# A change to a kernel

A Trainium2 kernel in raw Bass. Each change is traced through the code before it is run; then its result is given, and at the end why.

## The inputs

From the reference program:

~~~python
kernel_name = 'mk_early_fusion_d1_tok_img1024_r4_230333'
~~~

The reference program's inputs, by name, type and shape:

~~~text
x: float32 [64, 3, 96, 96]
txt: float32 [64, 32, 256]
L0_tok_W_lin: float32 [256, 768]
L0_tok_b_lin: float32 [256]
L0_tok_class_token: float32 [1, 1, 256]
L0_tok_position_embeddings: float32 [1, 37, 256]
L0_attn_W_dq: float32 [256, 64]
L0_attn_W_uq: float32 [64, 256]
L0_attn_q_ln_g: float32 [64]
L0_attn_q_ln_b: float32 [64]
L0_attn_W_dkv: float32 [256, 64]
L0_attn_W_ukv: float32 [64, 512]
L0_attn_kv_ln_g: float32 [64]
L0_attn_kv_ln_b: float32 [64]
L0_attn_W_o: float32 [256, 256]
L0_ffn_w12: float32 [8, 1024, 256]
L0_ffn_w3: float32 [8, 256, 512]
L0_ffn_gate_w: float32 [8, 256]
~~~

## The kernel

This version passes the check below. Parts that the changes do not touch are left out, as marked.

~~~python
import concourse.bass as bass
from concourse import mybir
from contextlib import ExitStack
P = 128
BATCH, IMG, TXT = 64, 36, 32
S = 1 + IMG + TXT
TOKENS = BATCH * S
D = 256
F = 768
FK = F // P
DK = D // P
IMG_TOKENS = BATCH * IMG
IMG_TILES = IMG_TOKENS // P
HEADS, DH = 16, 16
GROUPS = 4
UNITS = HEADS // GROUPS
PROJ = D // 4
E = 8
# ... lines 19 to 21 left out
TILES = (TOKENS * TOP - E) // P + E
# ... lines 23 to 27 left out
MASKED = -1e30
def build(nc, patches, txt, w_lin, base_rows, pos, w_down, gamma, beta, w_uq, w_ukv, w_o, w12, w3, gate, out):
# ... lines 30 to 33 left out
    AX = mybir.AxisListType
# ... lines 35 to 37 left out
    with ctx:
# ... lines 39 to 46 left out
        W12 = sb(ctx, "W12", [P, E * DK * 2 * HID])
        W3 = sb(ctx, "W3", [P, E * HK * D])
        rows = sb(ctx, "rows", [S, BATCH, REC])
        scores_all = sb(ctx, "scores_all", [S, BATCH, E])
        ident = sb(ctx, "ident", [P, P])
        weights_in = sem("weights_in")
        consts_ready = sem("consts_ready")
        embed_and_block(nc, ctx, sb, ps, sem, locals())
        route_and_experts(nc, ctx, sb, ps, sem, locals())
def after(eng, semaphore, value):
    if not (isinstance(value, int) and value <= 0):
        eng.wait_ge(semaphore, value)
# ... lines 59 to 67 left out
def embed(nc, sb, ps, sem, env):
    ALU, ACT = env["ALU"], env["ACT"]
    patches, out, emb_rows, slot_rows = env["patches"], env["out"], env["emb_rows"], env["slot_rows"]
    W12, W3, ident, weights_in, consts_ready = (env[n] for n in ("W12", "W3", "ident", "weights_in", "consts_ready"))
    base_sb, pos_sb, w_down_sb, gamma_sb, beta_sb = (env[n] for n in ("base_sb", "pos_sb", "w_down_sb", "gamma_sb", "beta_sb"))
    w_qk, w_v, w_o_sb, gate_sb, minus_half, zero_rows = (env[n] for n in ("w_qk", "w_v", "w_o_sb", "gate_sb", "minus_half", "zero_rows"))
    h_in, v_sb, small_in, pads_cleared = (env[n] for n in ("h_in", "v_sb", "small_in", "pads_cleared"))
    with ExitStack() as ctx:
# ... lines 76 to 87 left out
        def _(sp):
            sp.dma_start(w_lin_sb[:, :, :], env["w_lin"].rearrange("(k p) d -> p k d", p=P)).then_inc(w_lin_in, 16)
            for t in range(IMG_TILES):
# ... lines 91 to 95 left out
                if t == 0:
                    sp.dma_start(base_sb[:, :], env["base_rows"]).then_inc(small_in, 16)
                    sp.dma_start(pos_sb[:, :], env["pos"]).then_inc(small_in, 16)
                    sp.dma_start(w_down_sb[:, :, :],
# ... lines 100 to 103 left out
                    spread = w_qk[:, :, :].rearrange("p u (g d) -> p (u g) d", g=GROUPS)
                    sp.dma_start(spread[0:PROJ, :, 0:DH],
                                 env["w_uq"].rearrange("p (h d) -> p h d", d=DH)).then_inc(small_in, 16)
                    sp.dma_start(spread[PROJ:P, :, 0:DH],
                                 env["w_ukv"][:, 0:D].rearrange("p (h d) -> p h d", d=DH)).then_inc(small_in, 16)
# ... lines 109 to 116 left out
        def _(pool):
            pool.memset(w_qk[:, :, :], 0.0).then_inc(zeros_made, 1)
            pool.memset(zero_rows[:, :], 0.0).then_inc(zeros_made, 1)
            pool.memset(minus_half[:, :], -0.5).then_inc(consts_ready, 1)
            for n in range(2):
                pool.memset(v_sb[n][:, :, :], 1.0).then_inc(consts_ready, 1)
            pool.memset(ident[:, :], 0.0).then_inc(consts_ready, 1)
            pool.wait_ge(consts_ready, 4)
            pool.affine_select(out=ident[:, :], in_=ident[:, :], compare_op=ALU.not_equal, fill=1.0, base=0,
                               pattern=[[-1, P]], channel_multiplier=1).then_inc(consts_ready, 1)
            pool.wait_ge(zeros_made, 2)
            for t in range(0, TILES, 4):
                pool.dma_start(slot_rows[t * P:(t + 4) * P, :].rearrange("(n p) c -> p n c", p=P),
                               zero_rows[:, :].unsqueeze(1).to_broadcast([P, 4, REC])).then_inc(pads_cleared, 16)
            pool.dma_start(out[TOKENS:OUT_ROWS, :], zero_rows[:, 0:D]).then_inc(pads_cleared, 16)
        @block.scalar
        def _(act):
            for e in range(E):
                act.dma_start(W12[:, e * DK * 2 * HID:(e + 1) * DK * 2 * HID].rearrange("p (k h) -> p k h", k=DK),
# ... lines 136 to 138 left out
            for t in range(IMG_TILES):
# ... lines 140 to 142 left out
                act.activation(emb_sb[t % 2][:, :], ps_emb[t % 2], ACT.Copy).then_inc(emb_copied, 1)
# ... lines 144 to 146 left out
        def _(pe):
            pe.wait_ge(consts_ready, 5)
            pe.wait_ge(w_lin_in, 16)
            for t in range(IMG_TILES):
# ... lines 151 to 153 left out
                for k in range(FK):
                    mm = pe.matmul(ps_emb[t % 2], patch_sb[t % 2][:, k, :], w_lin_sb[:, k, :],
                                   start=(k == 0), stop=(k == FK - 1))
                mm.then_inc(emb_mm, 1)
def embed_and_block(nc, outer, sb, ps, sem, env):
    fp32, ALU, ACT, AX = env["fp32"], env["ALU"], env["ACT"], env["AX"]
    patches, txt, out = env["patches"], env["txt"], env["out"]
    emb_rows, slot_rows = env["emb_rows"], env["slot_rows"]
    W12, W3, rows, scores_all, ident = (env[n] for n in ("W12", "W3", "rows", "scores_all", "ident"))
    weights_in, consts_ready = env["weights_in"], env["consts_ready"]
    ctx = ExitStack()
    with ctx:
        base_sb = sb(ctx, "base_sb", [1 + IMG, D])
        pos_sb = sb(ctx, "pos_sb", [1 + IMG, D])
        w_down_sb = sb(ctx, "w_down_sb", [P, DK, P])
        gamma_sb = sb(ctx, "gamma_sb", [P, 1])
        beta_sb = sb(ctx, "beta_sb", [P, 1])
        w_qk = sb(ctx, "w_qk", [P, UNITS, P])
        w_v = sb(ctx, "w_v", [P, D])
        w_o_sb = sb(ctx, "w_o_sb", [P, DK, D])
        gate_sb = sb(ctx, "gate_sb", [P, DK, E])
        minus_half = sb(ctx, "minus_half", [S, 2])
        zero_rows = sb(ctx, "zero_rows", [P, REC])
        small_in = sem("small_in")
        pads_cleared = sem("pads_cleared")
        h_in = [sb(ctx, f"h_in{n}", [S, D]) for n in range(2)]
        v_sb = [sb(ctx, f"v_sb{n}", [S, HEADS, DH + 1]) for n in range(2)]
        embed(nc, sb, ps, sem, {**env, **locals()})
        stats1 = sb(ctx, "stats1", [S, 6])
        mv1 = sb(ctx, "mv1", [S, 2])
        rstd1 = sb(ctx, "rstd1", [S, 1])
        xn = sb(ctx, "xn", [S, D])
        xn_t = sb(ctx, "xn_t", [P, DK, S])
        stats_c = sb(ctx, "stats_c", [S, 2, 6])
        mv_c = sb(ctx, "mv_c", [S, 2, 2])
        rstd_c = sb(ctx, "rstd_c", [S, 2])
        cn = sb(ctx, "cn", [S, P])
        c_t = [sb(ctx, f"c_t{n}", [P, S]) for n in range(2)]
        q_t = sb(ctx, "q_t", [P, UNITS, S])
        k_t = sb(ctx, "k_t", [P, UNITS, S])
        probs = [sb(ctx, f"probs{n}", [S, HEADS, S]) for n in range(2)]
        zeros_out = sb(ctx, "zeros_out", [S, HEADS, S])
        row_max = sb(ctx, "row_max", [S, HEADS])
        p_t = [sb(ctx, f"p_t{n}", [S, UNITS * S]) for n in range(2)]
        inv_sum = sb(ctx, "inv_sum", [S, HEADS])
        o_norm = sb(ctx, "o_norm", [S, HEADS, DH])
        o_t = sb(ctx, "o_t", [P, DK, S])
        h_out = [sb(ctx, f"h_out{n}", [S, D]) for n in range(2)]
        stats2 = sb(ctx, "stats2", [S, 6])
        mv2 = sb(ctx, "mv2", [S, 2])
        rstd2 = sb(ctx, "rstd2", [S, 1])
        xn2 = sb(ctx, "xn2", [S, D])
        xn2_t = sb(ctx, "xn2_t", [P, DK, S])
        ps_scores = ps(ctx, "ps_scores", [P, GROUPS, 512])
        ps_pt = [ps(ctx, f"ps_pt{n}", [P, 512]) for n in range(2)]
        ps_in = ps(ctx, "ps_in", [P, 512])
        ps_out = ps(ctx, "ps_out", [P, 512])
        ps_xt = ps_in[:, 0:DK * S].rearrange("p (k s) -> p k s", k=DK)
        ps_down = ps_in[0:S, 144:144 + P]
        ps_ct = ps_in[:, 280:280 + S]
# ... lines 214 to 221 stand in the diff
        h_kept = sem("h_kept")
        stats1_done, mv1_done, rstd1_done = sem("stats1_done"), sem("mv1_done"), sem("rstd1_done")
        xn_ready = sem("xn_ready")
        xt_done, xt_copied = sem("xt_done"), sem("xt_copied")
        down_done = sem("down_done")
        stats_c_done, mv_c_done, rstd_c_done = sem("stats_c_done"), sem("mv_c_done"), sem("rstd_c_done")
        cn_ready = sem("cn_ready")
        ct_done, ct_copied = sem("ct_done"), sem("ct_copied")
        qk_done, qk_copied = sem("qk_done"), sem("qk_copied")
        v_done, v_copied = sem("v_done"), sem("v_copied")
        scores_done, scores_copied = sem("scores_done"), sem("scores_copied")
        causal_done = sem("causal_done")
        zero_marked, zero_masked, max_done, shifted, exp_done = (
            sem("zero_marked"), sem("zero_masked"), sem("max_done"), sem("shifted"), sem("exp_done"))
        pt_done, pt_copied, pv_unit = sem("pt_done"), sem("pt_copied"), sem("pv_unit")
        inv_done, o_ready = sem("inv_done"), sem("o_ready")
        ot_done, ot_copied, wo_done = sem("ot_done"), sem("ot_copied"), sem("wo_done")
        h_out_ready = sem("h_out_ready")
        h_stored = [sem(f"h_stored{n}") for n in range(2)]
        stats2_done, mv2_done, rstd2_done = sem("stats2_done"), sem("mv2_done"), sem("rstd2_done")
        aggr1, aggr2, aggr_c = sem("aggr1"), sem("aggr2"), sem("aggr_c")
# ... lines 243 to 249 stand in the diff
        def _(sp):
            def load(b, par):
                after(sp, xn_ready, b - 1)
                after(sp, h_kept, b - 1)
                if isinstance(b, int):
                    img, text = emb_rows[b * IMG:(b + 1) * IMG, :], txt[b * TXT:(b + 1) * TXT, :]
                else:
                    img, text = emb_rows[bass.ds(b * IMG, IMG), :], txt[bass.ds(b * TXT, TXT), :]
                sp.dma_start(h_in[par][0:1, :], zero_rows[0:1, 0:D]).then_inc(loaded[par], 16)
                sp.dma_start(h_in[par][1:1 + IMG, :], img).then_inc(loaded[par], 16)
                sp.dma_start(h_in[par][1 + IMG:S, :], text).then_inc(loaded[par], 16)
            def store(b, par):
                sp.wait_ge(h_out_ready, b + 1)
                dst = out[b * S:(b + 1) * S, :] if isinstance(b, int) else out[bass.ds(b * S, S), :]
                sp.dma_start(dst, h_out[par][:, :]).then_inc(h_stored[par], 16)
            def body(s, par, active):
                if active(0):
                    load(s, par)
                if active(4):
                    store(s - 4, par)
            peeled = run_steps(sp, body, HEAD, END, BATCH)
            for s in range(END, ALL):
                peeled(s, BATCH)
            for n in range(2):
                sp.wait_ge(h_stored[n], 16 * (BATCH // 2))
            sp.wait_ge(pads_cleared, 16 * (TILES // 4 + 1))
        @block.gpsimd
        def _(pool):
            masked = pool.to_reg(MASKED)
            def body(s, par, active):
                if active(0):
                    pool.wait_ge(mv1_done, s + 1)
                    after(pool, xn_ready, s)
# ... lines 283 to 288 stand in the diff
                    pool.tensor_tensor(rstd2[:, :], mv2[:, 1:2], minus_half[:, 0:1], ALU.pow).then_inc(rstd2_done, 1)
                if active(0):
                    pool.wait_ge(mv_c_done, s + 1)
                    after(pool, cn_ready, s)
                    pool.tensor_tensor(rstd_c[:, :], mv_c[:, :, 1], minus_half[:, :], ALU.pow).then_inc(rstd_c_done, 1)
# ... lines 294 to 305 stand in the diff
            for s in range(END, ALL):
                peeled(s, BATCH)
# ... lines 308 to 321 stand in the diff
                                   ACT.Copy).then_inc(qk_copied, 1)
                if active(2):
                    act.wait_ge(v_done, s - 1)
# ... lines 325 to 358 stand in the diff
                        mm = pe.transpose(ps_ot[:, k, :],
                                          o_norm[:, k * (P // DH):(k + 1) * (P // DH), :].rearrange("p h d -> p (h d)"),
                                          ident[0:S, 0:S])
                    mm.then_inc(ot_done, 1)
                if active(0):
                    pe.wait_ge(xn_ready, s + 1)
                    after(pe, ct_copied, s)
# ... lines 366 to 376 stand in the diff
                    ct = c_t[1 - par]
                    for u in range(UNITS):
                        pe.matmul(ps_scores[:, 0, u * S:(u + 1) * S], w_qk[0:PROJ, u, :], ct[0:PROJ, :],
                                  start=True, stop=True)
# ... lines 381 to 445 stand in the diff
        @block.vector
        def _(dve):
            dve.wait_ge(small_in, 16 * SMALL)
            dve.tensor_tensor(base_sb[:, :], base_sb[:, :], pos_sb[:, :], ALU.add).then_inc(base_ready, 1)
            dve.wait_ge(base_ready, 1)
            def body(s, par, active):
# ... lines 452 to 481 stand in the diff
                                      ALU.mult).then_inc(xn_ready, 1)
                if active(4):
                    b = s - 4
                    dve.wait_ge(wo_done, b + 1)
                    after(dve, h_stored[par], 16 * (b // 2) if isinstance(b, int) else (b - par) * 8)
                    hs = (rows[:, b, 0:D] if isinstance(b, int)
                          else rows[:, bass.ds(b, 1), 0:D].rearrange("p a d -> p (a d)"))
                    dve.tensor_tensor(h_out[par][:, :], ps_wo, hs, ALU.add).then_inc(h_out_ready, 1)
                    dve.wait_ge(h_out_ready, b + 1)
# ... lines 491 to 498 stand in the diff
                    dve.tensor_scalar(mv2[:, 1:2], mv2[:, 1:2], EPS, None, ALU.add).then_inc(mv2_done, 1)
                if active(0):
                    dve.wait_ge(down_done, s + 1)
                    for n in range(2):
                        stat = dve.bn_stats(stats_c[:, n, :], ps_down[:, n * PROJ:(n + 1) * PROJ])
# ... lines 504 to 525 stand in the diff
                    for n in range(2):
                        last = dve.tensor_scalar(cn[:, n * PROJ:(n + 1) * PROJ],
# ... lines 528 to 535 stand in the diff
                    dve.tensor_copy(dst, ps_gate).then_inc(gate_copied, 1)
            peeled = run_steps(dve, body, HEAD, END, BATCH)
            for s in range(END, ALL):
                peeled(s, BATCH)
def route_and_experts(nc, outer, sb, ps, sem, env):
    fp32, i32, ALU, ACT, AX = env["fp32"], env["i32"], env["ALU"], env["ACT"], env["AX"]
    out, slot_rows = env["out"], env["slot_rows"]
    W12, W3, rows, scores_all, ident = (env[n] for n in ("W12", "W3", "rows", "scores_all", "ident"))
    weights_in = env["weights_in"]
    ctx = ExitStack()
    with ctx:
        tie_rank = sb(ctx, "tie_rank", [S, E])
        before = sb(ctx, "before", [S, S])
        ones = sb(ctx, "ones", [S, S])
        iota_i = sb(ctx, "iota_i", [P, P], i32)
        token_i = sb(ctx, "token_i", [S, BATCH], i32)
        first = [sb(ctx, f"first{n}", [S, BATCH, E]) for n in range(TOP)]
        work = sb(ctx, "work", [S, BATCH, E])
        work2 = sb(ctx, "work2", [S, BATCH, E])
        rest = sb(ctx, "rest", [S, BATCH, E])
        top = [sb(ctx, f"top{n}", [S, BATCH]) for n in range(TOP)]
        small = sb(ctx, "small", [S, BATCH])
        both = sb(ctx, "both", [S, BATCH, E])
        running = sb(ctx, "running", [S, BATCH, E])
        count_i = sb(ctx, "count_i", [S, E], i32)
        tiles_f = sb(ctx, "tiles_f", [S, E])
        tile_end = sb(ctx, "tile_end", [S, E])
        tile_start = sb(ctx, "tile_start", [S, E])
        slot_f = sb(ctx, "slot_f", [S, TOP, BATCH])
        slot_i = sb(ctx, "slot_i", [S, TOP, BATCH], i32)
        tile_no = sb(ctx, "tile_no", [1, TILES])
        tile_expert = sb(ctx, "tile_expert", [1, TILES])
        tile_expert_i = sb(ctx, "tile_expert_i", [1, TILES], i32)
        trash_row = sb(ctx, "trash_row", [P, 1])
        my_slot = [sb(ctx, f"my_slot{n}", [P, 1]) for n in range(2)]
        x_in = [sb(ctx, f"x_in{n}", [P, REC]) for n in range(2)]
        x_t = [sb(ctx, f"x_t{n}", [P, DK, P]) for n in range(2)]
        gated = sb(ctx, "gated", [P, HID])
        hidden = [sb(ctx, f"hidden{n}", [P, HID]) for n in range(2)]
        hidden_t = [sb(ctx, f"hidden_t{n}", [P, HK, P]) for n in range(1)]
# ... lines 576 to 581 left out
        ps_xt = ps(ctx, "ps_xt_moe", [P, DK, P])
# ... lines 583 to 594 left out
        xt_done, xt_copied = sem("moe_xt_done"), sem("moe_xt_copied")
# ... lines 596 to 602 left out
        HEAD, END, ALL = 4, TILES, TILES + 2
        block = ctx.enter_context(nc.Block())
        @block.gpsimd
        def _(pool):
            pool.iota(token_i[:, :], pattern=[[S, BATCH]], base=1, channel_multiplier=1).then_inc(made, 1)
            pool.iota(iota_i[:, 0:E], pattern=[[-1, E]], base=E, channel_multiplier=0).then_inc(made, 1)
            pool.iota(iota_i[:, E:E + TILES], pattern=[[1, TILES]], base=0, channel_multiplier=0).then_inc(made, 1)
            pool.iota(iota_i[:, P - 1:P], pattern=[[0, 1]], base=0, channel_multiplier=1).then_inc(made, 1)
            pool.memset(ones[:, :], 1.0).then_inc(made, 1)
            pool.wait_ge(made, 5)
            pool.affine_select(out=before[:, :], in_=ones[:, :], compare_op=ALU.is_gt, fill=0.0, base=0,
                               pattern=[[1, S]], channel_multiplier=-1).then_inc(made, 1)
            pool.wait_ge(slots_ready, 1)
            for b in range(BATCH):
# ... lines 617 to 620 left out
            last_row = pool.to_reg(OUT_ROWS - 1)
            def body(s, par, active):
                if active(2):
                    t = s - 2
                    added = 16 * t if isinstance(t, int) else pool.to_reg(t * 16)
                    done = t + 1 if isinstance(t, int) else pool.to_reg(t + 1)
                    pool.wait_ge(slots_ready, 1)
                    after(pool, y_added, added)
                    pool.wait_ge(y_ready, done)
                    pool.wait_ge(dest_known, done)
                    pool.indirect_dma_start(
                        out=out[:, :], out_offset=bass.IndirectOffsetOnAxis(ap=dest[par][:, 0:1], axis=0),
                        in_=y_sb[par][:, :], in_offset=None, bounds_check=last_row,
                        compute_op=ALU.add).then_inc(y_added, 16)
            peeled = run_steps(pool, body, HEAD, END, TILES)
            for s in range(END, ALL):
# ... lines 637 to 639 left out
        def _(sp):
            sp.wait_ge(scattered, 16 * BATCH * TOP)
            def body(s, par, active):
                if active(0):
                    after(sp, xt_done, s - 1)
                    after(sp, dest_known, s - 1)
                    after(sp, weight_known, s - 1)
                    src = slot_rows[s * P:(s + 1) * P, :] if isinstance(s, int) else slot_rows[bass.ds(s * P, P), :]
                    sp.dma_start(x_in[par][:, :], src).then_inc(x_loaded[par], 16)
            peeled = run_steps(sp, body, HEAD, END, TILES)
        @block.vector
        def _(dve):
# ... lines 652 to 656 left out
            def per_expert(ap):
                return ap.unsqueeze(2).to_broadcast([S, BATCH, E])
            dve.wait_ge(made, 6)
            link(dve.tensor_copy(tie_rank[:, :], iota_i[0:S, 0:E]))
            link(dve.tensor_copy(tile_no[:, :], iota_i[0:1, E:E + TILES]))
            link(dve.tensor_scalar(trash_row[:, :], iota_i[:, P - 1:P], float(TOKENS + 1), None, ALU.add))
            for n in range(2):
                link(dve.tensor_scalar(my_slot[n][:, :], iota_i[:, P - 1:P], float(n * P), None, ALU.add))
            ranks = tie_rank[:, :].unsqueeze(1).to_broadcast([S, BATCH, E])
            scores = scores_all
            for n in range(TOP):
                link(dve.tensor_reduce(top[n][:, :], scores[:, :, :], AX.X, ALU.max))
                link(dve.tensor_tensor(work[:, :, :], scores[:, :, :], per_expert(top[n][:, :]), ALU.is_equal))
                link(dve.tensor_tensor(work[:, :, :], work[:, :, :], ranks, ALU.mult))
                link(dve.tensor_reduce(small[:, :], work[:, :, :], AX.X, ALU.max))
                link(dve.tensor_tensor(first[n][:, :, :], work[:, :, :], per_expert(small[:, :]), ALU.is_equal))
                if n == 0:
                    link(dve.scalar_tensor_tensor(rest[:, :, :], first[0][:, :, :], MASKED, scores_all[:, :, :],
                                                  ALU.mult, ALU.add))
                    scores = rest
            dve.tensor_tensor(both[:, :, :], first[0][:, :, :], first[1][:, :, :], ALU.add).then_inc(both_ready, 1)
            dve.tensor_tensor(small[:, :], top[1][:, :], top[0][:, :], ALU.subtract).then_inc(gap_ready, 1)
            dve.wait_ge(gap_exp, 1)
            link(dve.tensor_scalar(top[0][:, :], small[:, :], 1.0, None, ALU.add))
            link(dve.reciprocal(top[1][:, :], top[0][:, :]))
            link(dve.tensor_copy(rows[:, :, REC_P1], top[1][:, :]))
            link(dve.tensor_tensor(rows[:, :, REC_P2], top[1][:, :], small[:, :], ALU.mult))
            link(dve.tensor_copy(rows[:, :, REC_ID], token_i[:, :]))
            dve.wait_ge(prefix_done, 1)
            link(dve.tensor_copy(work[:, :, :], ps_total.rearrange("p (b e) -> p b e", e=E)))
            for e in range(E):
                link(dve.tensor_tensor_scan(running[:, :, e], work[:, :, e], work[:, :, e], 0.0, ALU.bypass, ALU.add)
                     if False else dve.tensor_tensor_scan(running[:, :, e], ones[:, 0:BATCH], work[:, :, e], 0.0,
                                                          ALU.mult, ALU.add))
            link(dve.tensor_scalar(count_i[:, :], running[:, BATCH - 1, :], float(P - 1), None, ALU.add))
            link(dve.tensor_scalar(count_i[:, :], count_i[:, :], P.bit_length() - 1, None, ALU.arith_shift_right))
            link(dve.tensor_copy(tiles_f[:, :], count_i[:, :]))
            link(dve.tensor_tensor_scan(tile_end[:, :], ones[:, 0:E], tiles_f[:, :], 0.0, ALU.mult, ALU.add))
            link(dve.tensor_tensor(tile_start[:, :], tile_end[:, :], tiles_f[:, :], ALU.subtract))
            link(dve.tensor_scalar(tiles_f[:, :], tile_start[:, :], float(P), None, ALU.mult))
            link(dve.tensor_tensor(work2[:, :, :], running[:, :, :], work[:, :, :], ALU.subtract))
            link(dve.tensor_tensor(work2[:, :, :], work2[:, :, :], ps_prefix.rearrange("p (b e) -> p b e", e=E), ALU.add))
            link(dve.tensor_tensor(work2[:, :, :], work2[:, :, :],
                                   tiles_f[:, :].unsqueeze(1).to_broadcast([S, BATCH, E]), ALU.add))
            for n in range(TOP):
                link(dve.tensor_tensor(work[:, :, :], work2[:, :, :], first[n][:, :, :], ALU.mult))
                link(dve.tensor_reduce(slot_f[:, n, :], work[:, :, :], AX.X, ALU.add))
            link(dve.tensor_copy(rows[:, :, REC_SLOT], slot_f[:, 0, :]))
            dve.tensor_copy(slot_i[:, :, :], slot_f[:, :, :]).then_inc(slots_ready, 1)
            link(dve.tensor_scalar(tile_expert[:, :], tile_no[:, :], tile_start[0:1, 1:2], None, ALU.is_ge))
            for e in range(2, E):
                link(dve.scalar_tensor_tensor(tile_expert[:, :], tile_no[:, :], tile_start[0:1, e:e + 1],
                                              tile_expert[:, :], ALU.is_ge, ALU.add))
            dve.tensor_copy(tile_expert_i[:, :], tile_expert[:, :]).then_inc(tile_expert_ready, 1)
            def body(s, par, active):
                if active(1):
                    t = s - 1
                    x, mine = x_in[1 - par], my_slot[1 - par]
                    dve.wait_ge(x_loaded[1 - par], 16 * (t // 2 + 1) if isinstance(t, int) else (t - (1 - par) + 2) * 8)
                    after(dve, slot_moved, t - 1)
                    after(dve, weight_known, t)
                    after(dve, dest_known, t)
                    dve.tensor_scalar(is_first[:, :], x[:, REC_SLOT:REC_SLOT + 1], mine[:, 0:1], None,
                                      ALU.is_equal).then_inc(first_known, 1)
                    dve.wait_ge(first_known, t + 1)
                    dve.tensor_scalar(second_p[:, :], is_first[:, :], 0.0, x[:, REC_P2:REC_P2 + 1], ALU.is_equal,
                                      ALU.mult).then_inc(second_known, 1)
                    dve.tensor_scalar(pad_row[:, :], x[:, REC_ID:REC_ID + 1], 0.0, trash_row[:, 0:1], ALU.is_equal,
                                      ALU.mult).then_inc(pad_known, 1)
                    dve.tensor_scalar(mine[:, :], mine[:, :], float(2 * P), None, ALU.add).then_inc(slot_moved, 1)
                    dve.wait_ge(second_known, t + 1)
                    dve.scalar_tensor_tensor(weight[1 - par][:, :], is_first[:, :], x[:, REC_P1:REC_P1 + 1],
                                             second_p[:, :], ALU.mult, ALU.add).then_inc(weight_known, 1)
                    dve.wait_ge(pad_known, t + 1)
                    after(dve, y_added, 16 * (t - 1) if isinstance(t, int) else (t - 1) * 16)
                    dve.scalar_tensor_tensor(dest[1 - par][:, :], pad_row[:, :], -1.0, x[:, REC_ID:REC_ID + 1],
                                             ALU.add, ALU.add).then_inc(dest_known, 1)
                if active(2):
# ... lines 735 to 737 left out
                    after(dve, y_added, 16 * (t - 1) if isinstance(t, int) else (t - 1) * 16)
                    dve.tensor_scalar(y_sb[par][:, :], ps_y[:, 0:D], weight[par][:, 0:1], None,
                                      ALU.mult).then_inc(y_ready, 1)
                if active(1):
                    t = s - 1
                    dve.wait_ge(silu_done, t + 1)
                    after(dve, ht_done, t - 1)
                    dve.tensor_tensor(hidden[1 - par][:, :], gated[:, :], ps_h[1 - par][:, 1, :],
                                      ALU.mult).then_inc(hidden_ready, 1)
            peeled = run_steps(dve, body, HEAD, END, TILES)
            for s in range(END, ALL):
                peeled(s, TILES)
        @block.scalar
        def _(act):
            act.wait_ge(gap_ready, 1)
            act.activation(small[:, :], small[:, :], ACT.Exp).then_inc(gap_exp, 1)
            def body(s, par, active):
                if active(0):
                    act.wait_ge(xt_done, s + 1)
                    after(act, h_done, s - 1)
                    act.activation(x_t[par][:, :, :], ps_xt[:, :, :], ACT.Copy).then_inc(xt_copied, 1)
                if active(2):
                    act.wait_ge(ht_done, s - 1)
                    act.activation(hidden_t[0][:, :, :], ps_ht[:, :, :], ACT.Copy).then_inc(ht_copied, 1)
                if active(1):
                    act.wait_ge(h_done, s)
                    after(act, hidden_ready, s - 1)
                    act.activation(gated[:, :], ps_h[1 - par][:, 0, :], ACT.Silu).then_inc(silu_done, 1)
            peeled = run_steps(act, body, HEAD, END, TILES)
            for s in range(END, ALL):
                peeled(s, TILES)
        @block.tensor
        def _(pe):
# ... lines 771 to 777 left out
            pe.wait_ge(weights_in, 16 * 2 * E)
            def body(s, par, active):
                if active(0):
                    pe.wait_ge(x_loaded[par], 16 * (s // 2 + 1) if isinstance(s, int) else (s - par + 2) * 8)
                    after(pe, xt_copied, s)
                    for k in range(DK):
                        mm = pe.transpose(ps_xt[:, k, :], x_in[par][:, k * P:(k + 1) * P], ident[:, :])
                    mm.then_inc(xt_done, 1)
                if active(2):
                    pe.wait_ge(hidden_ready, s - 1)
                    for c in range(HK):
                        mm = pe.transpose(ps_ht[:, c, :], hidden[par][:, c * P:(c + 1) * P], ident[:, :])
                    mm.then_inc(ht_done, 1)
                if active(1):
                    t = s - 1
                    e = expert_of(t)
                    pe.wait_ge(xt_copied, t + 1)
                    after(pe, hidden_ready, t - 1)
                    for half in range(2):
                        for k in range(DK):
                            mm = pe.matmul(ps_h[1 - par][:, half, :], x_t[1 - par][:, k, :],
                                           W12[:, bass.ds(e * (DK * 2 * HID) + (k * 2 + half) * HID, HID)],
                                           start=(k == 0), stop=(k == DK - 1))
                    mm.then_inc(h_done, 1)
                if active(2):
# ... lines 803 to 805 left out
                    after(pe, y_ready, t)
                    for c in range(HK):
                        mm = pe.matmul(ps_y[:, 0:D], hidden_t[0][:, c, :],
                                       W3[:, bass.ds(e * (HK * D) + c * D, D)],
                                       start=(c == 0), stop=(c == HK - 1))
                    mm.then_inc(y_done, 1)
            def expert_of(t):
                at = tile_expert_i[0:1, t:t + 1] if isinstance(t, int) else tile_expert_i[0:1, bass.ds(t, 1)]
                return pe.value_load(at, min_val=0, max_val=E - 1)
            peeled = run_steps(pe, body, HEAD, END, TILES)
            for s in range(END, ALL):
# ... lines 817 to 850 left out
~~~

## The check

Each version is built for the chip and then run in the instruction-level simulator with its race detector on. The run must end, and the outputs must be finite and agree with the reference within bounds. A version can fail by a data race, a semaphore race, a deadlock, NaN or inf, wrong values, a read of memory that it has not written, or a refusal by the build. The simulator fills memory that was never written with NaN and refuses most reads of bytes that still belong to an earlier tile.

## Change 1, to the kernel above

~~~diff
--- before.py
+++ after.py
@@ -214,8 +214,8 @@
         ps_o = ps_out[0:S, 0:HEADS * (DH + 1)].rearrange("p (h d) -> p h d", h=HEADS)
         ps_ot = ps_out[:, 0:DK * S].rearrange("p (k s) -> p k s", k=DK)
         ps_wo = ps_out[0:S, 144:144 + D]
-        ps_x2t = ps_out[:, 0:DK * S].rearrange("p (k s) -> p k s", k=DK)
-        ps_gate = ps_out[0:S, 144:144 + E]
+        ps_x2t = ps_scores[:, 3, 0:DK * S].rearrange("p (k s) -> p k s", k=DK)
+        ps_gate = ps_scores[0:S, 3, 144:144 + E]
         base_ready = sem("base_ready")
         loaded = [sem(f"loaded{n}") for n in range(2)]
         h_ready = sem("h_ready")
@@ -243,7 +243,7 @@
         xn2_ready, row_kept = sem("xn2_ready"), sem("row_kept")
         x2t_done, x2t_copied, gate_done, gate_copied = (
             sem("x2t_done"), sem("x2t_copied"), sem("gate_done"), sem("gate_copied"))
-        HEAD, END, ALL = 6, BATCH, BATCH + 4
+        HEAD, END, ALL = 8, BATCH, BATCH + 5
         SMALL = 10
         block = ctx.enter_context(nc.Block())
         @block.sync
@@ -283,6 +283,13 @@
                     pool.tensor_tensor(rstd1[:, :], mv1[:, 1:2], minus_half[:, 0:1], ALU.pow).then_inc(rstd1_done, 1)
                     pool.wait_ge(h_ready, s + 1)
                     pool.tensor_copy(batch_rows(s), h_in[par][:, :].unsqueeze(1)).then_inc(h_kept, 1)
+                if active(2):
+                    copied = s - 1 if isinstance(s, int) else pool.to_reg(s - 1)
+                    pool.wait_ge(consts_ready, 5)
+                    pool.wait_ge(scores_copied, copied)
+                    pr = probs[par]
+                    pool.affine_select(out=pr[:, :, :], in_=pr[:, :, :], compare_op=ALU.is_ge, fill=masked, base=0,
+                                       pattern=[[0, HEADS], [-1, S]], channel_multiplier=1).then_inc(causal_done, 1)
                 if active(4):
                     pool.wait_ge(mv2_done, s - 3)
                     after(pool, xn2_ready, s - 4)
@@ -294,12 +301,6 @@
                 if active(4):
                     pool.wait_ge(xn2_ready, s - 3)
                     pool.tensor_copy(batch_rows(s - 4), xn2[:, :].unsqueeze(1)).then_inc(row_kept, 1)
-                if active(1):
-                    pool.wait_ge(consts_ready, 5)
-                    pool.wait_ge(scores_copied, s)
-                    pr = probs[1 - par]
-                    pool.affine_select(out=pr[:, :, :], in_=pr[:, :, :], compare_op=ALU.is_ge, fill=masked, base=0,
-                                       pattern=[[0, HEADS], [-1, S]], channel_multiplier=1).then_inc(causal_done, 1)
             def batch_rows(b):
                 return rows[:, b:b + 1, 0:D] if isinstance(b, int) else rows[:, bass.ds(b, 1), 0:D]
             peeled = run_steps(pool, body, HEAD, END, BATCH)
@@ -308,14 +309,34 @@
         @block.scalar
         def _(act):
             def body(s, par, active):
+                if active(2):
+                    act.wait_ge(scores_done, s - 1)
+                    after(act, pt_done, (s - 3) * UNITS)
+                    act.activation(probs[par][:, :, :].rearrange("p (g u) s -> p g (u s)", g=GROUPS),
+                                   ps_scores[0:S, :, 0:UNITS * S], ACT.Copy).then_inc(scores_copied, 1)
                 if active(4):
                     act.wait_ge(ot_done, s - 3)
                     act.activation(o_t[:, :, :], ps_ot, ACT.Copy).then_inc(ot_copied, 1)
                 if active(0):
                     act.wait_ge(xt_done, s + 1)
                     act.activation(xn_t[:, :, :], ps_xt, ACT.Copy).then_inc(xt_copied, 1)
+                def copy_turned(u):
+                    n = (s - 3) * UNITS + u
+                    act.wait_ge(pt_done, n + 1)
+                    after(act, pv_unit, n - 1)
+                    act.activation(p_t[u % 2][:, :], ps_pt[u % 2][0:S, 0:UNITS * S], ACT.Copy).then_inc(pt_copied, 1)
+                if active(3):
+                    copy_turned(0)
+                    copy_turned(1)
+                if active(5):
+                    act.wait_ge(x2t_done, s - 4)
+                    act.activation(xn2_t[:, :, :], ps_x2t, ACT.Copy).then_inc(x2t_copied, 1)
+                if active(3):
+                    copy_turned(2)
+                    copy_turned(3)
                 if active(1):
                     act.wait_ge(qk_done, s)
+                    after(act, scores_done, s - 1)
                     act.activation(q_t[:, :, :], ps_scores[:, 0, 0:UNITS * S].rearrange("p (u s) -> p u s", u=UNITS),
                                    ACT.Copy)
                     act.activation(k_t[:, :, :], ps_scores[:, 1, 0:UNITS * S].rearrange("p (u s) -> p u s", u=UNITS),
@@ -325,34 +346,29 @@
                     after(act, pv_unit, (s - 3) * UNITS)
                     act.activation(v_sb[par][:, :, 0:DH], ps_scores[0:S, 2, 0:D].rearrange("p (h d) -> p h d", h=HEADS),
                                    ACT.Copy).then_inc(v_copied, 1)
-                if active(4):
-                    act.wait_ge(x2t_done, s - 3)
-                    act.activation(xn2_t[:, :, :], ps_x2t, ACT.Copy).then_inc(x2t_copied, 1)
+                    act.wait_ge(shifted, s - 1)
+                    act.activation(probs[par][:, :, :], probs[par][:, :, :], ACT.Exp,
+                                   scale=float(DH) ** -0.5).then_inc(exp_done, 1)
                 if active(0):
                     act.wait_ge(ct_done, s + 1)
                     after(act, v_done, s - 1)
                     act.activation(c_t[par][:, :], ps_ct, ACT.Identity, bias=beta_sb[:, 0:1],
                                    scale=gamma_sb[:, 0:1]).then_inc(ct_copied, 1)
-                if active(3):
-                    for u in range(UNITS):
-                        n = (s - 3) * UNITS + u
-                        act.wait_ge(pt_done, n + 1)
-                        after(act, pv_unit, n - 1)
-                        act.activation(p_t[u % 2][:, :], ps_pt[u % 2][0:S, 0:UNITS * S], ACT.Copy).then_inc(pt_copied, 1)
-                if active(1):
-                    act.wait_ge(scores_done, s)
-                    act.activation(probs[1 - par][:, :, :].rearrange("p (g u) s -> p g (u s)", g=GROUPS),
-                                   ps_scores[0:S, :, 0:UNITS * S], ACT.Copy).then_inc(scores_copied, 1)
-                if active(2):
-                    act.wait_ge(shifted, s - 1)
-                    act.activation(probs[par][:, :, :], probs[par][:, :, :], ACT.Exp,
-                                   scale=float(DH) ** -0.5).then_inc(exp_done, 1)
             peeled = run_steps(act, body, HEAD, END, BATCH)
             for s in range(END, ALL):
                 peeled(s, BATCH)
         @block.tensor
         def _(pe):
             def body(s, par, active):
+                if active(2):
+                    pe.wait_ge(qk_copied, s - 1)
+                    after(pe, v_copied, s - 2)
+                    after(pe, gate_copied, s - 5)
+                    for u in range(UNITS):
+                        for g in range(GROUPS):
+                            mm = pe.matmul(ps_scores[0:S, g, u * S:(u + 1) * S], q_t[32 * g:32 * g + DH, u, :],
+                                           k_t[32 * g:32 * g + DH, u, :], start=True, stop=True)
+                    mm.then_inc(scores_done, 1)
                 if active(4):
                     pe.wait_ge(o_ready, s - 3)
                     for k in range(DK):
@@ -366,11 +382,49 @@
                     for k in range(DK):
                         mm = pe.transpose(ps_xt[:, k, :], xn[:, k * P:(k + 1) * P], ident[0:S, 0:S])
                     mm.then_inc(xt_done, 1)
+                def turn(u):
+                    n = (s - 3) * UNITS + u
+                    if u == 0:
+                        pe.wait_ge(exp_done, s - 2)
+                    after(pe, pt_copied, n - 1)
+                    for g in range(GROUPS):
+                        mm = pe.transpose(ps_pt[u % 2][0:S, g * S:(g + 1) * S], probs[1 - par][:, g * UNITS + u, :],
+                                          ident[0:S, 0:S])
+                    mm.then_inc(pt_done, 1)
+                def times_v(u):
+                    n = (s - 3) * UNITS + u
+                    if u == 0:
+                        pe.wait_ge(v_copied, s - 2)
+                        after(pe, h_out_ready, s - 3)
+                    pe.wait_ge(pt_copied, n + 1)
+                    for g in range(GROUPS):
+                        mm = pe.matmul(ps_o[:, u * GROUPS + g, :], p_t[u % 2][:, g * S:(g + 1) * S],
+                                       v_sb[1 - par][:, u * GROUPS + g, :], start=True, stop=True)
+                    mm.then_inc(pv_unit, 1)
+                if active(3):
+                    turn(0)
+                    turn(1)
                 if active(4):
                     pe.wait_ge(ot_copied, s - 3)
                     for k in range(DK):
                         mm = pe.matmul(ps_wo, o_t[:, k, :], w_o_sb[:, k, :], start=(k == 0), stop=(k == DK - 1))
                     mm.then_inc(wo_done, 1)
+                if active(5):
+                    pe.wait_ge(xn2_ready, s - 4)
+                    after(pe, scores_copied, min(s - 1, BATCH) if isinstance(s, int) else s - 1)
+                    for k in range(DK):
+                        mm = pe.transpose(ps_x2t[:, k, :], xn2[:, k * P:(k + 1) * P], ident[0:S, 0:S])
+                    mm.then_inc(x2t_done, 1)
+                if active(0):
+                    pe.wait_ge(xt_copied, s + 1)
+                    for k in range(DK):
+                        mm = pe.matmul(ps_down, xn_t[:, k, :], w_down_sb[:, k, :], start=(k == 0), stop=(k == DK - 1))
+                    mm.then_inc(down_done, 1)
+                if active(3):
+                    times_v(0)
+                    turn(2)
+                    times_v(1)
+                    turn(3)
                 if active(1):
                     pe.wait_ge(ct_copied, s)
                     after(pe, scores_copied, s - 1)
@@ -381,65 +435,21 @@
                         mm = pe.matmul(ps_scores[:, 1, u * S:(u + 1) * S], w_qk[PROJ:P, u, :], ct[PROJ:P, :],
                                        start=True, stop=True)
                     mm.then_inc(qk_done, 1)
-                if active(2):
-                    after(pe, scores_copied, s - 1)
+                if active(3):
+                    times_v(2)
+                    times_v(3)
+                if active(2):
+                    pe.wait_ge(scores_copied, s - 1)
                     pe.matmul(ps_scores[0:S, 2, 0:D], c_t[par][PROJ:P, :], w_v[PROJ:P, :],
                               start=True, stop=True).then_inc(v_done, 1)
-                if active(0):
-                    pe.wait_ge(xt_copied, s + 1)
-                    for k in range(DK):
-                        mm = pe.matmul(ps_down, xn_t[:, k, :], w_down_sb[:, k, :], start=(k == 0), stop=(k == DK - 1))
-                    mm.then_inc(down_done, 1)
-                if active(4):
-                    pe.wait_ge(xn2_ready, s - 3)
-                    for k in range(DK):
-                        mm = pe.transpose(ps_x2t[:, k, :], xn2[:, k * P:(k + 1) * P], ident[0:S, 0:S])
-                    mm.then_inc(x2t_done, 1)
-                if active(0):
-                    pe.wait_ge(cn_ready, s + 1)
-                    pe.transpose(ps_ct, cn[:, :], ident[0:S, 0:S]).then_inc(ct_done, 1)
-                if active(4):
-                    pe.wait_ge(x2t_copied, s - 3)
+                if active(5):
+                    pe.wait_ge(x2t_copied, s - 4)
                     for k in range(DK):
                         mm = pe.matmul(ps_gate, xn2_t[:, k, :], gate_sb[:, k, :], start=(k == 0), stop=(k == DK - 1))
                     mm.then_inc(gate_done, 1)
-                if active(3):
-                    pr, v = probs[1 - par], v_sb[1 - par]
-                    def turn(u):
-                        n = (s - 3) * UNITS + u
-                        if u == 0:
-                            pe.wait_ge(exp_done, s - 2)
-                        after(pe, pt_copied, n - 1)
-                        for g in range(GROUPS):
-                            mm = pe.transpose(ps_pt[u % 2][0:S, g * S:(g + 1) * S], pr[:, g * UNITS + u, :],
-                                              ident[0:S, 0:S])
-                        mm.then_inc(pt_done, 1)
-                    def times_v(u):
-                        n = (s - 3) * UNITS + u
-                        if u == 0:
-                            pe.wait_ge(v_copied, s - 2)
-                            after(pe, gate_copied, s - 3)
-                        pe.wait_ge(pt_copied, n + 1)
-                        for g in range(GROUPS):
-                            mm = pe.matmul(ps_o[:, u * GROUPS + g, :], p_t[u % 2][:, g * S:(g + 1) * S],
-                                           v[:, u * GROUPS + g, :], start=True, stop=True)
-                        mm.then_inc(pv_unit, 1)
-                    turn(0)
-                    turn(1)
-                    times_v(0)
-                    turn(2)
-                    times_v(1)
-                    turn(3)
-                    times_v(2)
-                    times_v(3)
-                if active(1):
-                    pe.wait_ge(qk_copied, s)
-                    after(pe, v_copied, s - 1)
-                    for u in range(UNITS):
-                        for g in range(GROUPS):
-                            mm = pe.matmul(ps_scores[0:S, g, u * S:(u + 1) * S], q_t[32 * g:32 * g + DH, u, :],
-                                           k_t[32 * g:32 * g + DH, u, :], start=True, stop=True)
-                    mm.then_inc(scores_done, 1)
+                if active(0):
+                    pe.wait_ge(cn_ready, s + 1)
+                    pe.transpose(ps_ct, cn[:, :], ident[0:S, 0:S]).then_inc(ct_done, 1)
             peeled = run_steps(pe, body, HEAD, END, BATCH)
             for s in range(END, ALL):
                 peeled(s, BATCH)
@@ -452,30 +462,23 @@
                 if active(4):
                     dve.wait_ge(pv_unit, (s - 3) * UNITS)
                     dve.reciprocal(inv_sum[:, :], ps_o[:, :, DH]).then_inc(inv_done, 1)
+                if active(0):
+                    dve.wait_ge(loaded[par], 48 * (s // 2 + 1) if isinstance(s, int) else (s - par + 2) * 24)
+                    h = h_in[par]
+                    dve.tensor_tensor(h[0:1 + IMG, :], h[0:1 + IMG, :], base_sb[:, :], ALU.add).then_inc(h_ready, 1)
+                if active(0):
+                    dve.wait_ge(h_ready, s + 1)
+                    dve.bn_stats(stats1[:, :], h_in[par][:, :]).then_inc(stats1_done, 1)
+                    dve.wait_ge(stats1_done, s + 1)
+                if active(4):
                     dve.wait_ge(inv_done, s - 3)
                     dve.tensor_tensor(o_norm[:, :, :], ps_o[:, :, 0:DH],
                                       inv_sum[:, :].unsqueeze(2).to_broadcast([S, HEADS, DH]),
                                       ALU.mult).then_inc(o_ready, 1)
                 if active(0):
-                    dve.wait_ge(loaded[par], 48 * (s // 2 + 1) if isinstance(s, int) else (s - par + 2) * 24)
-                    h = h_in[par]
-                    dve.tensor_tensor(h[0:1 + IMG, :], h[0:1 + IMG, :], base_sb[:, :], ALU.add).then_inc(h_ready, 1)
-                    dve.wait_ge(h_ready, s + 1)
-                    dve.bn_stats(stats1[:, :], h[:, :]).then_inc(stats1_done, 1)
-                    dve.wait_ge(stats1_done, s + 1)
-                if active(2):
-                    dve.wait_ge(causal_done, s - 1)
-                    dve.tensor_scalar(zeros_out[:, :, :], probs[par][:, :, :], 0.0, MASKED, ALU.is_equal,
-                                      ALU.mult).then_inc(zero_marked, 1)
-                if active(0):
                     dve.bn_aggr(mv1[:, :], stats1[:, :]).then_inc(aggr1, 1)
                     dve.wait_ge(aggr1, s + 1)
                     dve.tensor_scalar(mv1[:, 1:2], mv1[:, 1:2], EPS, None, ALU.add).then_inc(mv1_done, 1)
-                if active(2):
-                    dve.wait_ge(zero_marked, s - 1)
-                    dve.tensor_tensor(probs[par][:, :, :], probs[par][:, :, :], zeros_out[:, :, :],
-                                      ALU.add).then_inc(zero_masked, 1)
-                if active(0):
                     dve.wait_ge(rstd1_done, s + 1)
                     after(dve, xt_done, s)
                     dve.tensor_scalar(xn[:, :], h_in[par][:, :], mv1[:, 0:1], rstd1[:, 0:1], ALU.subtract,
@@ -491,8 +494,9 @@
                     dve.bn_stats(stats2[:, :], h_out[par][:, :]).then_inc(stats2_done, 1)
                     dve.wait_ge(stats2_done, b + 1)
                 if active(2):
-                    dve.wait_ge(zero_masked, s - 1)
-                    dve.tensor_reduce(row_max[:, :], probs[par][:, :, :], AX.X, ALU.max).then_inc(max_done, 1)
+                    dve.wait_ge(causal_done, s - 1)
+                    dve.tensor_scalar(zeros_out[:, :, :], probs[par][:, :, :], 0.0, MASKED, ALU.is_equal,
+                                      ALU.mult).then_inc(zero_marked, 1)
                 if active(4):
                     dve.bn_aggr(mv2[:, :], stats2[:, :]).then_inc(aggr2, 1)
                     dve.wait_ge(aggr2, s - 3)
@@ -504,22 +508,18 @@
                     stat.then_inc(stats_c_done, 1)
                     dve.wait_ge(stats_c_done, s + 1)
                 if active(2):
-                    dve.wait_ge(max_done, s - 1)
-                    dve.tensor_tensor(probs[par][:, :, :], probs[par][:, :, :],
-                                      row_max[:, :].unsqueeze(2).to_broadcast([S, HEADS, S]),
-                                      ALU.subtract).then_inc(shifted, 1)
+                    dve.wait_ge(zero_marked, s - 1)
+                    dve.tensor_tensor(probs[par][:, :, :], probs[par][:, :, :], zeros_out[:, :, :],
+                                      ALU.add).then_inc(zero_masked, 1)
                 if active(0):
                     for n in range(2):
                         stat = dve.bn_aggr(mv_c[:, n, :], stats_c[:, n, :])
                     stat.then_inc(aggr_c, 1)
                     dve.wait_ge(aggr_c, s + 1)
                     dve.tensor_scalar(mv_c[:, :, 1], mv_c[:, :, 1], EPS, None, ALU.add).then_inc(mv_c_done, 1)
-                if active(4):
-                    dve.wait_ge(rstd2_done, s - 3)
-                    after(dve, x2t_done, s - 4)
-                    after(dve, row_kept, s - 4)
-                    dve.tensor_scalar(xn2[:, :], h_out[par][:, :], mv2[:, 0:1], rstd2[:, 0:1], ALU.subtract,
-                                      ALU.mult).then_inc(xn2_ready, 1)
+                if active(2):
+                    dve.wait_ge(zero_masked, s - 1)
+                    dve.tensor_reduce(row_max[:, :], probs[par][:, :, :], AX.X, ALU.max).then_inc(max_done, 1)
                 if active(0):
                     dve.wait_ge(rstd_c_done, s + 1)
                     after(dve, ct_done, s)
@@ -528,8 +528,19 @@
                                                  ps_down[:, n * PROJ:(n + 1) * PROJ], mv_c[:, n, 0:1],
                                                  rstd_c[:, n:n + 1], ALU.subtract, ALU.mult)
                     last.then_inc(cn_ready, 1)
-                if active(4):
-                    b = s - 4
+                if active(2):
+                    dve.wait_ge(max_done, s - 1)
+                    dve.tensor_tensor(probs[par][:, :, :], probs[par][:, :, :],
+                                      row_max[:, :].unsqueeze(2).to_broadcast([S, HEADS, S]),
+                                      ALU.subtract).then_inc(shifted, 1)
+                if active(4):
+                    dve.wait_ge(rstd2_done, s - 3)
+                    after(dve, x2t_done, s - 4)
+                    after(dve, row_kept, s - 4)
+                    dve.tensor_scalar(xn2[:, :], h_out[par][:, :], mv2[:, 0:1], rstd2[:, 0:1], ALU.subtract,
+                                      ALU.mult).then_inc(xn2_ready, 1)
+                if active(5):
+                    b = s - 5
                     dve.wait_ge(gate_done, b + 1)
                     dst = (scores_all[:, b, :] if isinstance(b, int)
                            else scores_all[:, bass.ds(b, 1), :].rearrange("p a e -> p (a e)"))
~~~

### Trace

1. The diff, in order.
 - `ps_x2t` and `ps_gate` move from `ps_out` to `ps_scores` bank 3, columns 0:138 and 144:152.
 - HEAD goes 6→8 and ALL goes 68→69.
 - Pool: the causal `affine_select` moves to `active(2)` on `probs[par]`.
 - ACT: the scores copy moves to `active(2)`, the turned copies are split, the x2t copy moves to `active(5)`, and `scores_done` guards q_t/k_t.
 - PE: scores move to `active(2)`, x2t and gate to `active(5)`, and `turn`/`times_v` are spread out. `times_v` waits `h_out_ready` instead of `gate_copied`.
 - DVE: the masking chain is shifted later, and the gate copy moves to `active(5)` with `b = s - 5`.

2. Step ranges. Taking `active(k)` as k ≤ s < k + 64, `active(5)` runs s = 5..68, giving b = 0..63, and ALL = 69 covers it. HEAD = 8 is even and 56 loop steps remain. The body of `run_steps` is left out. In the loop, register waits such as `s - 5` start at 3.

3. Does probs keep its order? At s = 10, scores for batch 8 are copied into `probs[0]` after `pt_done` 28, meaning all turns of batch 6. Pool waits `scores_copied` 9, DVE waits `causal_done` 9, ACT Exp waits `shifted` 9, and PE's turn in step 11 waits `exp_done` 9. All of these are batch 8, so the chain holds.

4. Are q_t, k_t and banks 0 to 2 ordered? At s = 10, PE scores wait `qk_copied` 9 and `v_copied` 8. Then qk for batch 9 waits `scores_copied` 9 before writing banks 0 and 1. ACT overwrites q_t after `scores_done` 9. V for batch 8 goes to bank 2, also after `scores_copied` 9. `c_t[0]` is overwritten after `v_done` 9, which is batch 8. The different row tiles go to different banks. This closes.

5. Is `ps_out` ordered? At s = 10, `o_ready` 7 lets ot(6) write, `ot_copied` 7 lets wo(6) write, DVE reads it for `h_out_ready` 7, and `times_v(0)` for batch 7 waits `h_out_ready` 7. DVE's reciprocal waits `pv_unit` 28. Losing `gate_copied` costs nothing here, since the gate has left this bank.

6. Is there a cycle? PE at step s takes scores, ot, xt, turn 0/1, wo, x2t, down, `times_v(0)`, turn 2 and so on. ACT takes scores copy, ot, xt, turned 0/1, x2t, turned 2/3, qk, v, Exp, ct. DVE's `x2t_done` s-4 is issued by PE on `xn2_ready` s-4, which comes from DVE step s-1. `down_done` needs only wo, x2t and `xt_copied`. `ct_done` needs `cn_ready`, which DVE reaches before xn2, and `gate_done` is waited last on DVE. At s = 2 the negative values are dropped by `after`. At s = 66, `min(65, 64)` prevents an unreachable wait. No cycle appears.

7. Are xn2 and xn2_t safe? DVE overwrites xn2 after `x2t_done` s-4 and `row_kept` s-4. ACT overwrites xn2_t after x2t for s-5 completes, which PE issues after gate(s-6). The Trainium skill's TensorE page states that matmuls start and complete in program order. This closes.

8. Bank 3 in steady state: can x2t or scores write while DVE still reads `ps_gate`? At s = 10, scores wait `after(pe, gate_copied, s - 5)` = 5, which is gate(4) from step 9. x2t(5) waits `scores_copied` 9, and gate(5) waits `x2t_copied` 6. Bank 3 is ordered here. The last step with scores is s = 65.

9. Bank 3 at s = 66 and 67: x2t has no `gate_copied` wait of its own. At 66, PE first takes ot(62), which waits `o_ready` 63. DVE issues that in step 66, after the gate copy of batch 60 in step 65. At 67, ot(63) waits `o_ready` 64, from DVE step 67, after gate copy 61 in step 66. DVE is strict FIFO, and its o_norm also waits on `inv_done` from the reciprocal placed after that copy, so the copy is behind it in practice. These two steps close through a side chain.

10. Bank 3 at s = 68: `active(4)` is false, as are 0 to 3. PE's only work is x2t(63) and gate(63). Before x2t(63) stand `pe.wait_ge(xn2_ready, s - 4)` = 64 and `scores_copied` 64, already met. `xn2_ready` 64 comes from DVE step 67. In that step DVE's order is

 `dve.tensor_scalar(xn2[:, :], ...).then_inc(xn2_ready, 1)`

 then, for b = 62,

 `dve.wait_ge(gate_done, b + 1)` and `dve.tensor_copy(dst, ps_gate)`.

 The gate copy of batch 62 is therefore behind the increment that releases x2t(63).

11. Could another wait cover it? PE's last waits in step 67 are `o_ready` 64, `ot_copied` 64, `xn2_ready` 63, `scores_copied` 64 and `x2t_copied` 63. `x2t_copied` 63 comes from ACT, which reads bank 3 but not the DVE copy. `gate_copied` appears on PE only in `active(2)`. The reverse order is not enforced either: the copy needs only `gate_done` 63, which is gate(62). Nothing orders the copy of gate(62) with x2t(63).

12. Do the two accesses really meet? x2t(63) writes bank 3 columns 0:138 on 128 partitions. The DVE copy reads bank 3 columns 144:152 on partitions 0:69. The bytes are disjoint, so values would survive a bytes-only view. The Trainium skill's PSUM page says a TensorE write and a VectorE read of one bank × 32-partition quadrant at the same time collide even on disjoint columns, and that guards must be by bank × quadrant. Quadrants 0 to 2 are shared.

13. Timing: xn2(63) needs the wo(63), h_out, statistics and rstd2 chain. Gate(62) needs the x2t(62) copy, two matmuls and little else, so `gate_done` 63 can be met by then. When xn2(63) ends, PE starts x2t(63) and DVE starts the copy almost together. ACT's copy of x2t(63) has no wait on that DVE read either.

14. Operands: the transposes stay fp32 in PSUM, and each output lies inside one 2 KiB bank. The gate's `start=True` clears bits of bank 3 after x2t is complete and copied, so no open accumulation is harmed. SBUF does not grow.

15. Weighing: the order of the main loop, the values and progress all hold. The one gap is the final drain step, where the scores wait and the ot wait that shielded bank 3 are both absent. The forecast is an unordered PE write against a DVE read in PSUM bank 3 at s = 68, reported as a data race by bank conflict. The remaining doubt is whether the detector counts disjoint columns of one bank.

Verdict before the run: it fails with a data race (chance of passing: 20 in 100).

### Result

The version failed with a data race.

~~~text
PsumBankConflict: PSUM bank conflict (core 0): PE WRITE(ps_scores) and the earlier DVE READ(ps_scores) both use PSUM bank 3, partitions 0-31, and nothing orders them: the earlier instruction is DVE instruction #1536 and engine PE is only synchronized with DVE instructions through #1535.
Prior Instruction I-2659 : DVE TensorCopy wait:S[gate_done]>=63 out=[dt.float32@scores_all_set+496:[[512, 69], [1, 8]]] in=[dt.float32@ps_scores_set+1680:[[2048, 69], [1, 8]]]  update:S[gate_copied]++1
Current Instruction I-2103 :  PE Matmult wait:S[scores_copied]>=64 out=[dt.float32@ps_scores_set+1536:[[2048, 128], [1, 69]]] in=[dt.float32@ident_set:[[128, 69], [1, 69]], dt.float32@xn2_set:[[256, 69], [1, 128]]] start_tensor_calc=True stop_tensor_calc=True is_transpose=True tile_size=(128, 128) tile_position=(0, 0) 
~~~

## Trying a fix

Step 10 found this. DVE #1536, waiting `gate_done` 63, is the gate copy of batch 62; the PE transpose waiting `scores_copied` 64 is x2t(63), ordered only through #1535. It needs `gate_copied` 63 before x2t, since no scores matmul carries that wait in the drain.

~~~diff
--- before.py
+++ after.py
@@ -413,4 +413,5 @@
                     pe.wait_ge(xn2_ready, s - 4)
                     after(pe, scores_copied, min(s - 1, BATCH) if isinstance(s, int) else s - 1)
+                    after(pe, gate_copied, s - 5)
                     for k in range(DK):
                         mm = pe.transpose(ps_x2t[:, k, :], xn2[:, k * P:(k + 1) * P], ident[0:S, 0:S])
~~~

At s = 68 the new wait asks for 63, which DVE supplies in step 67 from gate(62), already issued by PE, so no cycle arises. In steps with scores it repeats a met wait, and at s = 5 it is dropped. The next copy's increment needs a later gate matmul, so the semaphore does not race. No memory is added. The residual risk is a second fault that the first one hid. Chance of passing: 91 in 100.

The patched version passed the check.

The pass confirms that the missing order was the only fault this check sees; the patched version was not run on a chip. The patch cures the fault: it adds an order only at s = 68, and elsewhere its wait is already implied.

## Why change 1 failed

The deciding rule is the Trainium skill's PSUM page's: two engines may not be in one bank and quadrant at once, even on disjoint columns. Before the change, gate and x2t were both in `active(4)`. The transpose into `ps_out` followed `o_ready`, raised by DVE behind the previous gate copy.

On a chip an overlap would raise `PSUM_COLLISION` and can corrupt the gate read. Whether the two would overlap is not run.

The trace in hindsight. The forecast was right, by the reported cause. Steps 10 and 11 decided it and hold, and step 12 supplied the rule. Step 2 assumed the range of `active(k)`, since `run_steps` is left out; the printed waits for 63 and 64 fit it. Step 13's timing was an estimate, and the message shows only missing order. The result settles step 15's doubt: offsets 1680 and 1536 are 144 columns apart in one bank, and the check still objects. Step 6's "`down_done` needs only wo, x2t and `xt_copied`" is too narrow: PE also issues scores, ot, xt and turns 0 and 1 before down, each behind its own waits. The patched run ended, so those waits close no cycle.

To carry over. When a PSUM view moves to another bank, or its work to a later pipeline stage, check every drain step for the waits that live in earlier stages' blocks, and compare accesses by bank and quadrant.
